# A change to a kernel

A Trainium2 kernel in raw Bass. Each change is traced through the code before it is run; then its result is given, and at the end why.

## The inputs

From the reference program:

~~~python
kernel_name = 'mk_gnn_resnorm_d1_gnn_r32_a475a3'
~~~

The reference program's inputs, by name, type and shape:

~~~text
x: float32 [3125, 128]
src: int32 [53125]
dst: int32 [53125]
edge_attr_64: float32 [53125, 64]
L0_gnn_eps: float32 [3]
L0_gnn_edge_W: float32 [3, 64, 128]
L0_gnn_edge_b: float32 [3, 128]
L0_gnn_W1: float32 [3, 128, 128]
L0_gnn_b1: float32 [3, 128]
L0_gnn_bn_g: float32 [3, 128]
L0_gnn_bn_b: float32 [3, 128]
L0_gnn_bn_mean: float32 [3, 128]
L0_gnn_bn_var: float32 [3, 128]
L0_gnn_W2: float32 [3, 128, 128]
L0_gnn_b2: float32 [3, 128]
L0_gnn_ln_g: float32 [128]
L0_gnn_ln_b: float32 [128]
~~~

## The kernel

This version passes the check below. Parts that the changes do not touch are left out, as marked.

~~~python
import concourse.bass as bass
from concourse import mybir
from contextlib import ExitStack
NODES, FEAT, EDGE_FEAT, LAYERS, EDGES = 3125, 128, 64, 3, 53125
EPS = 1e-5
P = 128
BANK_COLS = 512
QUAD = 4
BLOCK_QUADS = 4
BLOCK_TILES = QUAD * BLOCK_QUADS
BLOCK_EDGES = BLOCK_TILES * P
BODIES = -(-EDGES // (2 * BLOCK_EDGES))
BLOCKS = 2 * BODIES
EDGE_TILES = BLOCKS * BLOCK_TILES
# ... lines 15 to 18 left out
NODE_TILE = -(-NODES // BLOCKS)
NODE_TILES = BLOCKS
NODES_PAD = NODE_TILES * NODE_TILE
SORT_WINDOW = 144
WINDOW = 64
OVERLAP = BANK_COLS - NODE_TILE
GROUP = BANK_COLS // FEAT
GROUPS = -(-NODE_TILES // GROUP)
GROUP_COLS = GROUP * NODE_TILE
B2_PARTS = 3
VECS = 6
SLICES = 25
SLICE = NODES // SLICES
HALF = BLOCK_TILES // 2
FIRST = (0, 1, 2, 3, 5, 6, 8, 9, 11, 13, 14, 16, 17, 19, 21, 22)
SPAN = (3, 4, 4, 5, 4, 5, 5, 5, 5, 4, 5, 4, 5, 4, 3, 3)
SPANS = max(SPAN)
RUNS = (((0, 8), (0, 8), (0, 8), (1, 8), (3, 8)), ((8, 16), (8, 16), (8, 16), (8, 14), (8, 13)))
PAIRS_OF = [sum(b - a for a, b in runs) for runs in RUNS]
PAIRS = max(PAIRS_OF)
CHUNKS = ((0, 8), (8, 14), (14, SLICES))
CHUNK_OF_QUAD = (0, 1, 2, 2)
MIDDLE = 1562
SRT_COLS = LAYERS * FEAT + 2
HOT_COLS = QUAD * (SORT_WINDOW + WINDOW) // 2
# ... lines 44 to 49 stand in the diff
RANK_GROUPS = ((0, 3), (3, 8), (8, BODIES))
RANKS_FROM = {1: 1, 14: 2}
RANK_STEPS = 7
SPLIT_FROM = 32
ATTR_SLOTS = 3
SCAN_PAD = 16
C_MASK, C_FIRST, C_LOW, C_HIGH = 0, 256, 256 + SORT_TILES, 256 + SORT_TILES + SLICES
C_BASE, C_NODE = C_HIGH + SLICES, C_HIGH + SLICES + BODIES
C_COLS = C_NODE + SPANS
def node(l, t):
    return l * NODE_TILES + t + 1
def pair_at(t, k):
    runs = RUNS[t // HALF]
    return sum(b - a for a, b in runs[:k]) + t - runs[k][0]
def constants():
    import numpy as np
    c = np.zeros((P, C_COLS), np.float32)
    c[:, C_MASK:C_MASK + 256] = np.tril(np.ones((BLOCK_TILES, BLOCK_TILES)), -1).reshape(1, -1)
    c[:, C_FIRST:C_FIRST + SORT_TILES] = np.tile(np.array(FIRST) + MIDDLE, BODIES)
    for s in range(SLICES):
        held = [t for t in range(BLOCK_TILES) if FIRST[t] <= s < FIRST[t] + SPAN[t]]
        c[:, C_LOW + s] = held[0] * P
        c[:, C_HIGH + s] = (held[-1] + 1) * P
# ... lines 73 to 75 left out
def build(nc, x, attr, src, dst, dst_first, tabs, edge_w, edge_b, vecs, w1, w2, b2, ln_g, ln_b, tables, srt, ep, relrow, kept, hotrow, out):
# ... lines 77 to 79 left out
    NT = NODE_TILE
    with ExitStack() as ctx:
# ... lines 82 to 92 left out
        z_sum = sb("z_sum", [P, (NODE_TILES - 1) * NT + BANK_COLS])
# ... lines 94 to 99 left out
        zT_all = z_sum[:, 0:NODES_PAD]
# ... lines 101 to 117 left out
        zeros_b = sb("zeros_b", [1, BANK_COLS], bf16)
# ... lines 119 to 128 left out
        iota_i = first_use(BANK_COLS, i32)
        iota_f = sb("iota_f", [P, BANK_COLS])
# ... lines 131 to 143 left out
        bank_i = first_use(BLOCKS * (BLOCK_QUADS + 1), i32).rearrange("p (b k) -> p b k", b=BLOCKS)
        bank_f = first_use(BLOCKS * (BLOCK_QUADS + 1)).rearrange("p (b k) -> p b k", b=BLOCKS)
# ... lines 146 to 150 left out
        meta_u = z_sum[:, 0:2 * SORT_TILES].rearrange("p (c d) -> p c d", d=2)
# ... lines 152 to 158 left out
        relc = z_sum[:, (NODE_TILES - 1) * NT + BANK_COLS - 2 * P:]
# ... lines 160 to 164 left out
        hot_s = sb("hot_s", [P, 2, QUAD * SORT_WINDOW])
        hot_p = sb("hot_p", [P, 2, QUAD * WINDOW])
        hot_stage = sb("hot_stage", [P, BLOCK_QUADS, HOT_COLS], bf16)
        stage_s = region[:, 0:BLOCK_QUADS * QUAD * SRT_COLS].rearrange("p (q t c) -> p q t c", q=BLOCK_QUADS, t=QUAD)
        away = sb("away", [P, HALF * P], f16)
        hot_words = 2 * PAIRS * P // 4
        hots_words = BLOCK_QUADS * HOT_COLS // 2
        hots = early_words[:, 0:hots_words].bitcast(bf16).rearrange("p (q c) -> p q c", q=BLOCK_QUADS)
        hot_g = [words.bitcast(f8).rearrange("p (h e) -> p h e", h=2) for words in
                 (early_words[:, hots_words:hots_words + hot_words], region[:, 0:hot_words])]
        later = early_words[:, hots_words + hot_words:]
        def node_buffer(n):
            at = hot_words + n * TAIL * FEAT
            return region[:, at:at + TAIL * FEAT].rearrange("p (h d) -> p h d", h=TAIL)
        x_first = later[0:NT, 2 * QUAD * FEAT:2 * QUAD * FEAT + 4 * FEAT].rearrange("p (s h d) -> p s h d", s=2, h=2)
        x_eps, norm = node_buffer(0)[0:NT], node_buffer(1)[0:NT]
        zT, hT = node_buffer(2)[:, :, 0:NT], node_buffer(3)[:, :, 0:NT]
        attr_x = sb("attr_x", [P, ATTR_SLOTS, QUAD * P])
        stage_p = terms[:, 0:6, :].rearrange("p (h k) e -> p h (k e)", h=2)
        one_s = xr[:, 0:SORT_TILES * SLICES // 2].bitcast(bf16).rearrange("p (c s) -> p c s", s=SLICES)
        scan = [words[:, 0:BODIES * (SCAN_PAD + SLICES)].rearrange("p (g s) -> p g s", s=SCAN_PAD + SLICES)
                for words in (region, xr[:, SORT_TILES * SLICES // 2:])]
        scratch = z_sum[:, 2 * SORT_TILES:]
        g_pre, g_msgs, g_attr = terms[:, 0:2, :], terms[:, 2:4, :], terms[:, 4:8, :]
        src_t = sb("src_t", [P, BLOCK_QUADS, QUAD], i32)
        onehot_all = region[:, 0:GROUP_COLS]
# ... lines 191 to 202 stand in the diff
            return bank(h)[:, second * P:second * P + NT]
        def tail_y(h):
            return ps[0:NT, h * BANK_COLS + 2 * P:h * BANK_COLS + 2 * P + FEAT]
        def x_part(part, s):
            words = xr if part == 1 else xs
            return words[0:SLICE, :].bitcast(bf16)[:, 2 * s * FEAT + (part < 2):2 * (s + 1) * FEAT:2]
        def even_blocks(columns):
            return columns.rearrange("p (j two t) -> p j two t", two=2, t=BLOCK_TILES)[:, :, 0, :]
        def odd_blocks(columns):
            return columns.rearrange("p (j two t) -> p j two t", two=2, t=BLOCK_TILES)[:, :, 1, :]
        x_loaded = sem("x_loaded")
        xs_loaded = [sem(f"xs_loaded{n}") for n in range(len(CHUNKS))]
        xin_loaded = sem("xin_loaded")
        src_loaded = sem("src_loaded")
        edges_loaded = sem("edges_loaded")
        wf_loaded = sem("wf_loaded")
        weights_loaded = sem("weights_loaded")
        attr_loaded = [sem(f"attr_loaded{n}") for n in range(ATTR_SLOTS)]
        ident_zero = sem("ident_zero")
        iota_made = sem("iota_made")
        consts_ready = sem("consts_ready")
        one_ready = sem("one_ready")
        ranks_filled = sem("ranks_filled")
# ... lines 226 to 240 left out
        relT_filled = sem("relT_filled")
        relT_ready = sem("relT_ready")
# ... lines 243 to 265 left out
        flushed = sem("flushed")
        z_summed = sem("z_summed")
        w1_ready = sem("w1_ready")
        x_eps_ready = sem("x_eps_ready")
        xT_ready = sem("xT_ready")
# ... lines 271 to 328 left out
        def _(sp):
# ... lines 330 to 356 left out
            def store_rel(piece):
                tiles = min(SORT_TILES - piece * P, P)
                sp.wait_ge(relT_ready, piece + 1)
# ... lines 360 to 481 left out
            with sp.Else():
                for n in range(len(CHUNKS)):
                    sp.wait_ge(xs_loaded[n], 16 * len(TABLE_ROWS))
                sp.dma_start(x_in, x[0:NODES_PAD, :].rearrange("(t p) d -> p t d", p=NT)).then_inc(xin_loaded, 16)
                for slot in range(ATTR_SLOTS):
                    sp.wait_ge(attr_loaded[slot], 16)
                with sp.Fori(0, LAYERS) as l:
                    with sp.Fori(0, BLOCKS) as b:
                        for k in range(BLOCK_QUADS):
                            wait_alone(sp, "sp", gg_taken, l * QUADS + b * BLOCK_QUADS + (k + 1))
                            sp.dma_start(g_attr[0:EDGE_FEAT, k, :],
                                         attr[bass.ds(b * EDGE_FEAT, EDGE_FEAT), k * QUAD * P:(k + 1) * QUAD * P]
                                         ).then_inc(gg_loaded[k], 16)
                            sp.dma_start(src_t[:, k, :], src[:, bass.ds(b * BLOCK_TILES + k * QUAD, QUAD)]
                                         ).then_inc(gg_loaded[k], 16)
                for g, ts in enumerate(groups()):
                    sp.wait_ge(out_ready, g + 1)
                    sp.dma_start(out[ts.start * NT:ts.stop * NT, :].rearrange("(t p) d -> p t d", p=NT),
                                 result[:, ts, :]).then_inc(out_stored, 16)
                sp.wait_ge(out_stored, 16 * GROUPS)
        @block.gpsimd
        def _(pool):
            nc.gpsimd.iota(iota_i[:, :], pattern=[[1, BANK_COLS]], base=0, channel_multiplier=0).then_inc(iota_made, 1)
# ... lines 505 to 512 stand in the diff
            nc.gpsimd.affine_select(out=ident[:, :], in_=ident[:, :], compare_op=ALU.not_equal, fill=1.0,
                                    base=0, pattern=[[-1, P]], channel_multiplier=1).then_inc(iota_made, 1)
            def gather(l, source, j, q):
                for t in range(QUAD):
                    c = (2 * j + 1) * BLOCK_TILES + q * QUAD + t
                    pool.indirect_dma_start(
                        rows[:, q, t * FEAT:(t + 1) * FEAT], None, source,
                        bass.IndirectOffsetOnAxis(ap=src_i[:, c:c + 1], axis=0),
                    ).then_inc(gathered[q], 16)
            pool.wait_ge(src_loaded, 16)
            for q in range(BLOCK_QUADS):
                gather(0, x, 0, q)
            pool.wait_ge(flag_ready, 1)
            general = pool.value_load(flag[0:1, 0:1])
            with pool.If(general == 0):
                for j in range(BODIES):
                    for n, (a, _) in enumerate(RANK_GROUPS):
                        if j == a:
                            pool.wait_ge(pos_ready, n + 1)
                    for q in range(BLOCK_QUADS):
                        for t in range(QUAD):
                            if t % 2 == 0:
                                pool.wait_ge(es_taken, half_of(j * BLOCK_QUADS + q + 1, t // 2))
                            c = j * BLOCK_TILES + q * QUAD + t
# ... lines 537 to 547 left out
            with pool.Else():
                for q in range(BLOCK_QUADS):
                    pool.wait_ge(gathered[q], 16 * QUAD)
                for l, source in enumerate([x] + tables):
                    if l >= 1:
                        pool.wait_ge(table_ready, 16 * l)
                    with pool.Fori(0, BLOCKS) as b:
                        for k in range(BLOCK_QUADS):
                            wait_alone(pool, "pool", gg_loaded[k], (b + (1 + l * BLOCKS)) * 32)
# ... lines 557 to 562 left out
        def _(act):
# ... lines 564 to 578 left out
            def staged(j, q):
# ... lines 580 to 585 left out
                for half in range(2):
                    tiles = slice(2 * half, 2 * half + 2)
                    act.wait_ge(es_filled, half_of(n, half))
                    nc.scalar.activation(stage_s[:, q, tiles, 0:LAYERS * FEAT],
                                         ps[:, 0:QUAD * BANK_COLS].rearrange("p (t c) -> p t c", t=QUAD)
# ... lines 591 to 598 left out
            def widen(l, j, q):
# ... lines 600 to 602 left out
                nc.scalar.activation(hot_s[:, q % 2, :], packed[:, 0:QUAD * SORT_WINDOW], ACT.Copy).then_inc(hs_ready, 1)
                wait_alone(act, "act", p_done, l * LAYER_QUADS + j * BLOCK_QUADS + (q + BLOCK_QUADS - 1))
                nc.scalar.activation(hot_p[:, q % 2, :], packed[:, QUAD * SORT_WINDOW:], ACT.Copy).then_inc(hp_ready, 1)
# ... lines 606 to 678 left out
            with act.If(general == 0):
                for j in range(BODIES):
                    if j == REL_BODY:
                        act.wait_ge(relT_filled, 1)
                        nc.scalar.activation(relT[:, 0, :], rel_cols(3), ACT.Copy).then_inc(relT_ready, 1)
                    for q in range(BLOCK_QUADS):
                        staged(j, q)
                def layer(l, final):
# ... lines 687 to 692 left out
                    else:
                        with act.Fori(0, 2) as j:
                            body(l, j, False)
                        with act.Fori(2, BODIES - 1) as j:
# ... lines 697 to 719 left out
            with act.Else():
# ... lines 721 to 723 left out
                with act.Fori(0, LAYERS) as l:
# ... lines 725 to 727 left out
                    with act.Fori(0, BLOCKS) as b:
# ... lines 729 to 734 left out
                    for g, ts in enumerate(groups()):
                        n = (ts.stop - ts.start) * NT
                        ins = nc.scalar.activation(zT_all[:, g * GROUP_COLS:g * GROUP_COLS + n], bank(g, n), ACT.Copy)
                    ins.then_inc(g_step, 1)
                    wait_alone(act, "act", g_step, step + 2)
                    for g, ts in enumerate(groups()):
                        n = (ts.stop - ts.start) * NT
                        ins = nc.scalar.activation(hT_all[:, g * GROUP_COLS:g * GROUP_COLS + n], bank(g, n), ACT.Relu,
# ... lines 743 to 749 left out
                    for n, table in enumerate(tables):
                        with act.If(l == n):
                            act.dma_start(table.rearrange("(t p) d -> p t d", p=NT), x_cur[:, :, :]
                                          ).then_inc(table_ready, 16)
                    act.sem_inc(g_step, 1)
                for g, ts in enumerate(groups()):
                    act.wait_ge(last_var, g + 1)
                    nc.scalar.activation(std[:, ts], mean_var[:, ts, 1], ACT.Sqrt, bias=eps_col[0:NT, :]).then_inc(last_std, 1)
        @block.vector
        def _(dve):
            done = [0]
            def step(ins):
                done[0] += 1
                ins.then_inc(dve_step, 1)
                dve.wait_ge(dve_step, done[0])
            nc.vector.memset(eps_col[:, :], EPS).then_inc(eps_ready, 1)
            nc.vector.memset(ones[:, :], 1.0)
            nc.vector.memset(zeros_b[:, :], 0.0)
            nc.vector.memset(b2_split[:, :, :], 0.0)
            step(nc.vector.memset(ones_b[:, :], 1.0))
            for semaphore, value in ((es_taken, 2), (ep_taken, 2), (ep_stored[0], 16), (ep_stored[1], 16),
                                     (g_filled, BLOCK_QUADS), (s_added, BLOCK_QUADS), (s_done, BLOCK_QUADS),
                                     (p_done, BLOCK_QUADS), (gg_taken, BLOCK_QUADS), (g_used, 1)):
                dve.sem_inc(semaphore, value)
# ... lines 774 to 780 stand in the diff
            step(nc.vector.tensor_copy(sources.rearrange("p (j t) -> p j t", t=BLOCK_TILES), even_blocks(src_i[:, :])))
            nc.vector.tensor_scalar(tri[:, :], iota_f[:, 0:P], part_f[:, :], None, ALU.is_gt)
            step(nc.vector.tensor_scalar(bucket[:, :], sources, 1.0 / SLICES, -0.48, ALU.mult, ALU.add))
            step(nc.vector.tensor_scalar(bucket[:, :], bucket[:, :], MAGIC, None, ALU.add))
            step(nc.vector.tensor_scalar(bucket[:, :], bucket[:, :], MAGIC, None, ALU.subtract))
            step(nc.vector.scalar_tensor_tensor(bucket[:, :], bucket[:, :], -float(SLICES), sources, ALU.mult, ALU.add))
            some_slices = [P, BODIES, QUAD, SLICES]
            for q in range(BLOCK_QUADS):
                tiles = slice(q * QUAD, (q + 1) * QUAD)
                nc.vector.tensor_tensor(
                    one_s.rearrange("p (g t) s -> p g t s", t=BLOCK_TILES)[:, :, tiles, :],
                    iota_f[:, 0:SLICES].unsqueeze(1).unsqueeze(1).to_broadcast(some_slices),
                    bucket[:, :].rearrange("p (g t) -> p g t", t=BLOCK_TILES)[:, :, tiles].unsqueeze(3)
                    .to_broadcast(some_slices), ALU.is_equal).then_inc(one_ready, 1)
            dve.wait_ge(edges_loaded, 48)
            nc.vector.tensor_copy(dst_f[:, :], dst_i[:, :])
            step(nc.vector.tensor_copy(first_f[:, :], first_i[:, :]))
            nc.vector.tensor_tensor(dst_rel[:, :], dst_f[:, :], first_f[:, :], ALU.subtract)
            step(nc.vector.tensor_tensor(col_f[:, :], first_f[:, 0:EDGE_TILES:QUAD], base_i[:, :], ALU.add))
            cols_by_block = col_f[:, :].rearrange("p (j two k) -> p j two k", two=2, k=BLOCK_QUADS)
            nc.vector.tensor_copy(meta_u[:, :, 1].rearrange("p (j t) -> p j t", t=BLOCK_TILES), even_blocks(dst_rel[:, :]))
            nc.vector.tensor_reduce(ends[:, 0:1], even_blocks(dst_rel[:, :]), AX.XY, ALU.max)
            nc.vector.tensor_reduce(ends[:, 1:2], odd_blocks(dst_rel[:, :]), AX.XY, ALU.max)
            nc.vector.tensor_reduce(ends[:, 2:3], dst_rel[:, :], AX.X, ALU.min)
# ... lines 805 to 807 left out
            def same(a, b, part):
# ... lines 809 to 818 left out
                else:
                    step(nc.vector.tensor_reduce(rank[:, a * BLOCK_TILES:b * BLOCK_TILES],
                                                 scratch[:, 0:n * 256].rearrange("p (c u) -> p c u", u=BLOCK_TILES),
                                                 AX.X, ALU.add))
            def places(a, b, part):
# ... lines 824 to 831 left out
                elif part == 1:
                    step(nc.vector.tensor_reduce(pos_f[:, columns], picked.rearrange("p (c s) -> p c s", s=SLICES),
                                                 AX.X, ALU.add))
                elif part == 2:
                    step(nc.vector.tensor_tensor(pos_f[:, columns], pos_f[:, columns], rank[:, columns], ALU.add))
# ... lines 837 to 839 left out
            step(nc.vector.tensor_copy(scan[0][:, :, SCAN_PAD + 1:], bank(1, BODIES * SLICES)
                                       .rearrange("p (g s) -> p g s", s=SLICES)[:, :, 0:SLICES - 1]))
            for n in range(5):
                of, to, back = scan[n % 2], scan[1 - n % 2], SCAN_PAD - 2 ** n
                step(nc.vector.tensor_tensor(to[:, :, SCAN_PAD:], of[:, :, SCAN_PAD:], of[:, :, back:back + SLICES], ALU.add))
            counted = scan[1][:, :, SCAN_PAD:]
            nc.vector.tensor_tensor(starts[:, :, :], bank(0, BODIES * SLICES).rearrange("p (g s) -> p g s", s=SLICES),
                                    tab[:, C_BASE:C_BASE + BODIES].unsqueeze(2).to_broadcast([P, BODIES, SLICES]), ALU.add)
# ... lines 848 to 854 left out
            for n, (limit, compare) in enumerate((
                    (SORT_WINDOW, ALU.is_ge), (WINDOW, ALU.is_ge), (0, ALU.is_lt), (BANK_COLS - SORT_WINDOW, ALU.is_gt),
                    (BANK_COLS - WINDOW, ALU.is_gt), (0, ALU.is_lt), (0, ALU.is_lt), (0, ALU.is_gt))):
                ins = nc.vector.tensor_scalar(misfits[:, n:n + 1], ends[:, n:n + 1], float(limit), None, compare)
            step(ins)
            nc.vector.tensor_reduce(misfit[:, :], misfits[:, :], AX.X, ALU.add).then_inc(misfit_ready, 1)
            step(nc.vector.tensor_tensor(starts[:, :, :], starts[:, :, :], counted, ALU.add))
            dve.wait_ge(misfit_sum, 1)
            nc.vector.tensor_copy(flag[:, :], ps[0:1, 2 * BANK_COLS:2 * BANK_COLS + 1]).then_inc(flag_ready, 1)
            dve.wait_ge(flag_ready, 1)
            general = dve.value_load(flag[0:1, 0:1])
            def columns_of_windows():
                step(nc.vector.tensor_copy(bank_f[:, :, :], bank_i[:, :, :]))
                step(nc.vector.tensor_tensor(bank_f[:, :, 0:BLOCK_QUADS], bank_f[:, :, 0:BLOCK_QUADS],
                                             col_f[:, :].rearrange("p (b k) -> p b k", k=BLOCK_QUADS), ALU.add))
# ... lines 870 to 872 left out
            def normalisation():
# ... lines 874 to 879 left out
                step(nc.vector.tensor_tensor(bn_bias[:, :], bn_bias[:, :], vec[:, :, 2], ALU.add))
                step(nc.vector.tensor_scalar(eps1[:, :], vec[:, :, 5], 1.0, None, ALU.add))
            def bias_part(n):
                left = b2_rows if n == 0 else b2_rest
                step(nc.vector.tensor_copy(b2_part[:, :, :], left[:, :, :]))
                step(nc.vector.scalar_tensor_tensor(b2_split[:, :, :], b2_part[:, :, :], ident[0:B2_PARTS, n:n + 1],
                                                    b2_split[:, :, :], ALU.mult, ALU.add))
                step(nc.vector.tensor_tensor(b2_rest[:, :, :], left[:, :, :], b2_part[:, :, :], ALU.subtract))
            def staged(n):
                shape = [P, 2, LAYERS, FEAT]
                dve.wait_ge(ep_stored[n % 2], 16 * (n // 2 + 1))
                for half in range(2):
                    tiles = slice(2 * half, 2 * half + 2)
                    dve.wait_ge(ep_filled, half_of(n, half))
                    nc.vector.tensor_tensor(
                        stage_p[:, n % 2, :].rearrange("p (l t d) -> p t l d", l=LAYERS, t=QUAD)[:, tiles],
                        ps[:, BLOCK_QUADS * BANK_COLS:8 * BANK_COLS].rearrange("p (t c) -> p t c", t=QUAD)
                        [:, tiles, 0:LAYERS * FEAT].rearrange("p t (l d) -> p t l d", l=LAYERS),
                        eb_all[:, :, :].unsqueeze(1).to_broadcast(shape), ALU.add).then_inc(ep_taken, 1)
            def hots_of(g, first=0, stop=BLOCK_QUADS):
# ... lines 900 to 903 left out
                for at, window, relative in (
                        (0, SORT_WINDOW, meta_s[:, g * BLOCK_TILES:(g + 1) * BLOCK_TILES, 1]),
                        (QUAD * SORT_WINDOW, WINDOW,
# ... lines 907 to 922 left out
            def split_x(l, chunks=range(len(CHUNKS)), steps=range(3)):
# ... lines 924 to 926 left out
                def biased(n):
# ... lines 928 to 931 left out
                    nc.vector.tensor_tensor(blocks, blocks, eb_all[0:SLICE, bass.ds(l, 1), :].to_broadcast(shape),
                                            ALU.add).then_inc(x_biased, 1)
# ... lines 934 to 960 left out
                    a, b = RUNS[h][k]
                    at = pair_at(a, k) * P
                    ins = nc.vector.tensor_scalar(
                        hot_g[j % 2][:, h, at:at + (b - a) * P], relB[:, j % 2, h, (a - h * HALF) * P:(b - h * HALF) * P],
                        tab[:, C_NODE + k:C_NODE + k + 1], None, ALU.is_equal, saturate=False)
                if j == 0 and stop == SPANS:
                    ins.then_inc(hot_here[j % 2][h], 16)
                elif stop == SPANS - 1:
                    ins.then_inc(hot_here[j % 2][h], 8)
            def quad(l, j, q):
                return l * LAYER_QUADS + j * BLOCK_QUADS + q
            def add_s(l, j, q):
                dve.wait_ge(es_loaded[q], (l * BODIES + (j + 1)) * 16)
                dve.wait_ge(g_filled, quad(l, j, q) + (BLOCK_QUADS + 1))
                nc.vector.tensor_tensor(terms[:, q, :], bank(q), terms[:, q, :], ALU.add).then_inc(s_added, 1)
            def add_p(l, j, q):
                mine = terms[:, BLOCK_QUADS + q, :]
                dve.wait_ge(epl_loaded[q], (l * BODIES + (j + 1)) * 16)
                dve.wait_ge(gathered[q], (l * BODIES + (j + 1)) * (16 * QUAD))
                nc.vector.tensor_tensor(mine, rows[:, q, :], mine, ALU.add).then_inc(p_added, 1)
            def flush(l, j, h, first=False):
                s = j * 2 + h
                if not first:
# ... lines 984 to 997 stand in the diff
                nc.vector.tensor_tensor(zT[:, h, :], zh(h, 0), z_sum[:, bass.ds((t + 1) * NT, NT)],
                                        ALU.add).then_inc(z_ready, 1)
            def node_stats(l, t, h, upto, y=y_cols):
                dve.wait_ge(y_ready, node(l, upto))
                nc.vector.bn_stats(stats[:, h, :], y(h)).then_inc(stats_ready, 1)
                wait_alone(dve, "dve", stats_ready, node(l, t))
                nc.vector.bn_aggr(mean_var[:, h, :], stats[:, h, :]).then_inc(var_ready, 1)
            def node_norm(l, t, h, upto, y=y_cols):
                dve.wait_ge(std_ready, node(l, t))
                nc.vector.reciprocal(rstd[:, h:h + 1], std[:, h:h + 1]).then_inc(rstd_ready, 1)
                dve.wait_ge(var_ready, node(l, t))
                nc.vector.scalar_tensor_tensor(norm[:, h, :], y(h), mean_var[:, h, 0:1], g_rows[0:NT, :],
                                               ALU.subtract, ALU.mult).then_inc(rstd_ready, 1)
                dve.wait_ge(rstd_ready, node(l, t) * 2)
                nc.vector.scalar_tensor_tensor(norm[:, h, :], norm[:, h, :], rstd[:, h:h + 1], b_rows[0:NT, :],
                                               ALU.mult, ALU.add).then_inc(norm_ready, 1)
            def final_sum(t, h, loaded, slot):
                dve.wait_ge(x_first_loaded[slot], loaded)
                dve.wait_ge(norm_ready, node(LAYERS - 1, t))
                nc.vector.scalar_tensor_tensor(one(x_cur, t), norm[:, h, :], 0.0, x_first[:, slot, h % 2, :],
                                               ALU.max, ALU.add).then_inc(fin_added, 1)
                dve.wait_ge(fin_added, t + 1)
                nc.vector.bn_stats(stats[:, TAIL + h, :], one(x_cur, t)).then_inc(fin_stats, 1)
# ... lines 1021 to 1029 left out
            def body(l, j, flushes, nodes, builds, last=False, final=None, visit=None):
# ... lines 1031 to 1038 left out
                if builds and j == 2:
                    dve.wait_ge(relT_filled, 2)
                    nc.vector.tensor_copy(relT[0:SORT_TILES - P, 1, :], rel_cols(7)[0:SORT_TILES - P]).then_inc(relT_ready, 1)
# ... lines 1042 to 1077 left out
            with dve.If(general == 0):
# ... lines 1079 to 1083 left out
                for n in range(LAYER_QUADS):
                    staged(n)
                    for start, group in RANKS_FROM.items():
                        if start <= n < start + 3:
                            same(*RANK_GROUPS[group], n - start)
                        elif start + 3 <= n < start + RANK_STEPS:
                            places(*RANK_GROUPS[group], n - start - 3)
                    if n == 8:
                        columns_of_windows()
                        normalisation()
                    if 9 <= n < 9 + B2_PARTS:
                        bias_part(n - 9)
                    g, piece = divmod(n - 2 - 2 * BLOCK_QUADS, BLOCK_QUADS)
                    if g >= 0 and piece < 3:
                        hots_of(g, (0, 1, 3)[piece], (1, 3, 4)[piece])
                        if (g + 1) * BLOCK_TILES == P and piece == 0:
                            turn_rel(0)
                    if SPLIT_FROM <= n < SPLIT_FROM + 3 * len(CHUNKS):
                        split_x(0, [(n - SPLIT_FROM) // 3], [(n - SPLIT_FROM) % 3])
                    if n == 46:
                        build_hots(0, 0, 0, 2)
                    if n == 47:
                        build_hots(0, 0, 2)
                    if n == 49:
                        build_hots(0, 1, 0, 2)
# ... lines 1109 to 1116 stand in the diff
                    first = NODE_TILES - TAIL
                    node_sum(l, first, 0, first, True, tail_zh)
                    flush(l, BODIES - 1, 0)
                    node_sum(l, first + 1, 1, first + 1, True, tail_zh)
                    flush(l, BODIES - 1, 1)
                    for h in range(2, TAIL):
                        node_sum(l, first + h, h, first + h, True, tail_zh)
                    def summed(h):
                        if final:
                            j = BODIES + h // 2
                            final_sum(first + h, h, 16 * (j // 2), j % 2)
                    if final:
                        for h in range(2):
                            final_norm(first - 2 + h, h)
                    node_stats(l, first, 0, first, tail_y)
                    for h in range(1, TAIL):
                        node_stats(l, first + h, h, first + h, tail_y)
                        node_norm(l, first + h - 1, h - 1, None, tail_y)
                        summed(h - 1)
                    node_norm(l, first + TAIL - 1, TAIL - 1, None, tail_y)
                    summed(TAIL - 1)
                    if final:
                        for h in range(TAIL):
                            final_norm(first + h, h)
                add_s(0, 0, 0)
                add_p(0, 0, 0)
                for j in range(BODIES):
                    body(0, j, "first" if j == 1 else j > 1, j > 1, True, last=j == BODIES - 1)
                nodes_at_end(0)
                for l in range(1, LAYERS):
                    split_x(l)
                    add_s(l, 0, 0)
                    add_p(l, 0, 0)
# ... lines 1150 to 1156 stand in the diff
                    else:
                        for j in range(2, BODIES):
                            body(l, j, True, True, False, last=j == BODIES - 1, final="first" if j == 2 else "later",
                                 visit=(j % 2, 16 * (j // 2)))
                        nodes_at_end(l, True)
            with dve.Else():
                done[0] = before_branch
                columns_of_windows()
                normalisation()
                for n in range(B2_PARTS):
                    bias_part(n)
                dve.sem_inc(tables_ready, 1)
                with dve.Fori(0, LAYERS) as l:
                    with dve.Fori(0, BLOCKS) as b:
                        for k in range(BLOCK_QUADS):
                            q = l * QUADS + b * BLOCK_QUADS + k
                            dve.wait_ge(gg_filled, q + 1)
                            dve.wait_ge(gg_rows[k], (l * BLOCKS + (b + 1)) * (16 * QUAD))
                            nc.vector.tensor_tensor(g_pre[:, k % 2, :], bank(7), rows[:, k, :],
                                                    ALU.add).then_inc(gg_taken, 1)
                            for j in range(QUAD):
                                for g in range(GROUPS):
                                    dve.wait_ge(g_used, (q * QUAD + j) * GROUPS + (g + 1))
                                    nc.vector.tensor_scalar(
                                        onehot_all, iota_f[:, 0:GROUP_COLS], float(g * GROUP_COLS),
                                        dst_f[:, bass.ds(b * BLOCK_TILES + (k * QUAD + j), 1)],
                                        ALU.add, ALU.is_equal).then_inc(g_hot, 1)
                    at = l * 6
                    dve.wait_ge(g_step, at + 4)
                    for g, ts in enumerate(groups()):
                        for t in range(ts.start, ts.stop):
                            c = g * BANK_COLS + (t - ts.start) * FEAT
                            ins = nc.vector.bn_stats(stats[:, t, :], ps[0:NT, c:c + FEAT])
# ... lines 1190 to 1196 left out
                    for g, ts in enumerate(groups()):
                        for t in range(ts.start, ts.stop):
                            c = g * BANK_COLS + (t - ts.start) * FEAT
                            ins = nc.vector.scalar_tensor_tensor(
                                result[:, t, :], ps[0:NT, c:c + FEAT], mean_var[:, t, 0:1], g_rows[0:NT, :],
# ... lines 1202 to 1205 left out
                    for t in range(NODE_TILES):
                        ins = nc.vector.scalar_tensor_tensor(
                            result[:, t, :], result[:, t, :], rstd[:, t:t + 1], b_rows[0:NT, :], ALU.mult, ALU.add)
# ... lines 1209 to 1216 left out
                def last_stats(ts):
                    ending(nc.vector.tensor_tensor(x_in[:, ts, :], x_in[:, ts, :], x_cur[:, ts, :], ALU.add))
# ... lines 1219 to 1237 left out
        def _(pe):
            for t in range(BLOCK_TILES):
                if t % QUAD == 0:
                    pe.wait_ge(one_ready, t // QUAD + 1)
                for b, weights in enumerate((tri, ones_b)):
                    ins = nc.tensor.matmul(bank(b, BODIES * SLICES).rearrange("p (g s) -> p g s", s=SLICES), weights[:, :],
# ... lines 1244 to 1247 left out
            nc.tensor.matmul(ps[0:1, 2 * BANK_COLS:2 * BANK_COLS + 1], misfit[:, :], ones[:, :], start=True,
# ... lines 1249 to 1251 left out
            def staged(j, q):
# ... lines 1253 to 1255 left out
                for half in range(2):
                    pe.wait_ge(es_taken, half_of(n, half))
                    pe.wait_ge(ep_taken, half_of(n, half))
                    for t in range(2 * half, 2 * half + 2):
                        cut = slice(t * P, (t + 1) * P)
                        of_s = nc.tensor.matmul(bank(t, width), attr_x[0:EDGE_FEAT, slot, cut], wf[0:EDGE_FEAT, :],
                                                start=True, stop=True, skip_group_check=True)
                        of_p = nc.tensor.matmul(bank(BLOCK_QUADS + t, width), attr_x[EDGE_FEAT:P, slot, cut],
                                                wf[EDGE_FEAT:P, :], start=True, stop=True, skip_group_check=True)
                    of_s.then_inc(es_filled, 1)
                    of_p.then_inc(ep_filled, 1)
            def gather(l, j, q):
                v, h = l * BODIES + j, q // 2
                pe.wait_ge(hot_here[v % 2][h], (v // 2 + 1) * 16)
                if j == 0:
                    pe.wait_ge(x_split, l * len(CHUNKS) + CHUNK_OF_QUAD[q] + 1)
                pe.wait_ge(s_added, v * BLOCK_QUADS + q + 1)
                for t in range(q * QUAD, (q + 1) * QUAD):
                    c = (t % QUAD) * FEAT
                    for k in range(SPAN[t]):
                        at = pair_at(t, k) * P
                        for part in range(3):
                            ins = nc.tensor.matmul(bank(q)[:, c:c + FEAT], hot_g[v % 2][0:SLICE, h, at:at + P],
                                                   x_part(part, FIRST[t] + k), start=k == 0 and part == 0,
# ... lines 1280 to 1286 stand in the diff
                pe.wait_ge(s_relu, v * BLOCK_QUADS + q + 1)
                for t in range(QUAD):
                    ins = nc.tensor.matmul(ps[:, bass.ds(col, SORT_WINDOW)], terms[:, q, t * FEAT:(t + 1) * FEAT],
                                           hot_s[:, q % 2, t * SORT_WINDOW:(t + 1) * SORT_WINDOW], start=False, stop=False,
                                           skip_group_check=True)
                ins.then_inc(s_done, 1)
            def scatter_p(l, j, q, col):
                v = l * BODIES + j
                pe.wait_ge(hp_ready, v * BLOCK_QUADS + q + 1)
                pe.wait_ge(p_relu, v * BLOCK_QUADS + q + 1)
                for t in range(QUAD):
                    ins = nc.tensor.matmul(ps[:, bass.ds(col, WINDOW)],
                                           terms[:, BLOCK_QUADS + q, t * FEAT:(t + 1) * FEAT],
                                           hot_p[:, q % 2, t * WINDOW:(t + 1) * WINDOW], start=False, stop=False,
                                           skip_group_check=True)
                ins.then_inc(p_done, 1)
            def transposed(l, t, h, zh=zh_cols):
                pe.wait_ge(x_eps_ready, node(l, t))
                nc.tensor.matmul(zh(h, 0), x_eps[:, h, :], ident[0:NT, 0:NT],
                                 start=True, stop=True, skip_group_check=True).then_inc(xT_ready, 1)
            def hidden(l, t, h, upto, zh=zh_cols):
                pe.wait_ge(w1_ready, l + 1)
                pe.wait_ge(z_ready, node(l, upto))
                nc.tensor.matmul(zh(h, 1), w1_cur[:, :], zT[:, h, :],
                                 start=True, stop=True, skip_group_check=True).then_inc(h_ready, 1)
            def output(l, t, h, upto, y=y_cols):
                pe.wait_ge(hT_ready, node(l, upto))
                nc.tensor.matmul(y(h), ones_b[0:B2_PARTS, 0:NT], b2_split[:, l, :], start=True, stop=False,
                                 skip_group_check=True)
                nc.tensor.matmul(y(h), hT[:, h, :], w2_all[:, l, :],
                                 start=False, stop=True, skip_group_check=True).then_inc(y_ready, 1)
            def turn_rel(piece, b):
                pe.wait_ge(relc_ready, piece + 1)
                nc.tensor.matmul(rel_cols(b), relc[:, piece * P:(piece + 1) * P], ident[:, :], start=True, stop=True,
                                 skip_group_check=True).then_inc(relT_filled, 1)
            def body(l, j):
                nodes, last = j >= 2, j == BODIES - 1
                a, b = (j * 2 - 4, 0), (j * 2 - 3, 1)
                first = NODE_TILES - TAIL
                def column(k):
# ... lines 1327 to 1333 stand in the diff
                gather(l, j, 2)
                cleared(l, j * 2)
                col = column(0)
                scatter_s(l, j, 0, col)
                cleared(l, j * 2 + 1)
                scatter_p(l, j, 0, column(1))
                gather(l, j, 3)
                if nodes:
                    hidden(l, *a, b[0])
                    hidden(l, *b, b[0])
                scatter_s(l, j, 1, col)
# ... lines 1345 to 1352 stand in the diff
                scatter_s(l, j, 2, col)
                scatter_p(l, j, 2, column(3))
                if not last:
                    gather(l, j + 1, 1)
                else:
                    pe.wait_ge(s_added, (l + 1) * LAYER_QUADS + BLOCK_QUADS)
                    for h in range(TAIL):
                        transposed(l, first + h, h, tail_zh)
                scatter_s(l, j, 3, col)
                scatter_p(l, j, 3, column(4))
                if l == 0 and j == 1:
                    turn_rel(1, 7)
                if last:
                    for h in range(TAIL):
                        hidden(l, first + h, h, first + h, tail_zh)
                    for h in range(TAIL):
                        output(l, first + h, h, first + h, tail_y)
            with pe.If(general == 0):
                pe.wait_ge(wf_loaded, 16)
                for j in range(BODIES):
                    if j == REL_BODY:
                        pe.wait_ge(es_taken, half_of(REL_BODY * BLOCK_QUADS, 1))
                        turn_rel(0, 3)
                        pe.wait_ge(relT_ready, 1)
# ... lines 1377 to 1387 left out
            with pe.Else():
                pe.wait_ge(tables_ready, 1)
                with pe.Fori(0, LAYERS) as l:
                    pe.wait_ge(x_eps_ready, l + 1)
                    for g, ts in enumerate(groups()):
                        for t in range(ts.start, ts.stop):
                            c = g * BANK_COLS + (t - ts.start) * NT
                            nc.tensor.matmul(ps[:, c:c + NT], result[:, t, :], ident[0:NT, 0:NT],
                                             start=t == ts.start, stop=False, skip_group_check=True)
                    with pe.Fori(0, BLOCKS) as b:
                        for k in range(BLOCK_QUADS):
                            q = l * QUADS + b * BLOCK_QUADS + k
                            pe.wait_ge(gg_loaded[k], (l * BLOCKS + (b + 1)) * 32)
                            wait_alone(pe, "pe", gg_taken, q + BLOCK_QUADS)
                            for j in range(QUAD):
                                nc.tensor.matmul(bank(7)[:, j * FEAT:(j + 1) * FEAT], ones_b[0:B2_PARTS, :],
                                                 b2_split[:, bass.ds(l + LAYERS, 1), :].rearrange("p a d -> p (a d)"),
                                                 start=True, stop=False, skip_group_check=True)
                                ins = nc.tensor.matmul(bank(7)[:, j * FEAT:(j + 1) * FEAT],
# ... lines 1407 to 1410 left out
                            for j in range(QUAD):
                                for g in range(GROUPS):
                                    pe.wait_ge(g_hot, (q * QUAD + j) * GROUPS + (g + 1))
                                    nc.tensor.matmul(bank(g, GROUP_COLS), g_msgs[:, k % 2, j * FEAT:(j + 1) * FEAT],
# ... lines 1415 to 1421 left out
                    for g, ts in enumerate(groups()):
                        n = (ts.stop - ts.start) * NT
                        ins = nc.tensor.matmul(bank(g, n), w1_cur[:, :], zT_all[:, g * GROUP_COLS:g * GROUP_COLS + n],
# ... lines 1425 to 1427 left out
                    for g, ts in enumerate(groups()):
                        n = ts.stop - ts.start
                        nc.tensor.matmul(ps[0:NT, g * BANK_COLS:g * BANK_COLS + n * FEAT], ones_b[0:B2_PARTS, 0:NT],
                                         b2_split[:, bass.ds(l, 1), :].to_broadcast([B2_PARTS, n, FEAT]),
                                         start=True, stop=False, skip_group_check=True)
                        for t in range(ts.start, ts.stop):
                            c = g * BANK_COLS + (t - ts.start) * FEAT
                            ins = nc.tensor.matmul(ps[0:NT, c:c + FEAT], hT_all[:, t * NT:(t + 1) * NT], one(w2_all, l),
                                                   start=False, stop=t == ts.stop - 1, skip_group_check=True)
                    ins.then_inc(g_step, 1)
def kernel(**inputs):
# ... lines 1439 to 1458 left out
    arrays = {
        "x": pad(inputs["x"], NODES_PAD),
        "attr": attr.reshape(BLOCKS, BLOCK_TILES * P, EDGE_FEAT).transpose(0, 2, 1).reshape(-1, BLOCK_TILES * P),
# ... lines 1462 to 1489 left out
~~~

## The check

Each version is built for the chip and then run in the instruction-level simulator with its race detector on. The run must end, and the outputs must be finite and agree with the reference within bounds. A version can fail by a data race, a semaphore race, a deadlock, NaN or inf, wrong values, a read of memory that it has not written, or a refusal by the build. The simulator fills memory that was never written with NaN and refuses most reads of bytes that still belong to an earlier tile.

## Change 1, to the kernel above

~~~diff
--- before.py
+++ after.py
@@ -44,6 +44,7 @@
 EARLY_NODES = 20
 TABLE_ROWS = ((0, 96), (96, 112), (112, SLICE))
 TAIL = 4
+Z_BANKS = 3
 REL_BODY = 10
 VISITS = LAYERS * BODIES
 MAGIC = 12582912.0
@@ -191,12 +192,12 @@
         ps = ctx.enter_context(nc.psum_tensor("ps", [P, 8 * BANK_COLS], f32))
         def bank(b, n=BANK_COLS):
             return ps[:, b * BANK_COLS:b * BANK_COLS + n]
-        def z_bank(h):
-            return bank(BLOCK_QUADS + h)
+        def z_bank(b):
+            return bank(BLOCK_QUADS + b % Z_BANKS)
         def zh_cols(h, second):
-            return bank(6)[:, second * 256 + h * P:second * 256 + h * P + NT]
+            return bank(7)[:, h * P:h * P + NT]
         def y_cols(h):
-            return ps[0:NT, 7 * BANK_COLS + h * FEAT:7 * BANK_COLS + (h + 1) * FEAT]
+            return ps[0:NT, 7 * BANK_COLS + (2 + h) * FEAT:7 * BANK_COLS + (3 + h) * FEAT]
         def rel_cols(b):
             return bank(b)[:, BANK_COLS - P:]
         def tail_zh(h, second):
@@ -505,8 +506,11 @@
             nc.gpsimd.iota(part_i[:, :], pattern=[[0, 1]], base=0, channel_multiplier=1).then_inc(iota_made, 1)
             nc.gpsimd.iota(base_i[:, :], pattern=[[-NT, BLOCKS], [0, BLOCK_QUADS]], base=NT,
                            channel_multiplier=0).then_inc(iota_made, 1)
-            nc.gpsimd.iota(bank_i[:, :, :].rearrange("p (i h) k -> p i h k", h=2),
-                           pattern=[[0, BODIES], [BANK_COLS, 2], [0, BLOCK_QUADS + 1]],
+            whole = BLOCKS // Z_BANKS * Z_BANKS
+            nc.gpsimd.iota(bank_i[:, 0:whole, :].rearrange("p (i h) k -> p i h k", h=Z_BANKS),
+                           pattern=[[0, whole // Z_BANKS], [BANK_COLS, Z_BANKS], [0, BLOCK_QUADS + 1]],
+                           base=BLOCK_QUADS * BANK_COLS, channel_multiplier=0).then_inc(iota_made, 1)
+            nc.gpsimd.iota(bank_i[:, whole:, :], pattern=[[BANK_COLS, BLOCKS - whole], [0, BLOCK_QUADS + 1]],
                            base=BLOCK_QUADS * BANK_COLS, channel_multiplier=0).then_inc(iota_made, 1)
             nc.gpsimd.memset(ident[:, :], 0.0).then_inc(ident_zero, 1)
             pool.wait_ge(ident_zero, 1)
@@ -774,7 +778,7 @@
             for words in scan:
                 nc.vector.memset(words[:, :, 0:SCAN_PAD + 1], 0.0)
             dve.wait_ge(src_loaded, 16)
-            dve.wait_ge(iota_made, 5)
+            dve.wait_ge(iota_made, 6)
             sources = meta_u[:, :, 0]
             nc.vector.tensor_copy(part_f[:, :], part_i[:, :])
             nc.vector.tensor_copy(iota_f[:, :], iota_i[:, :])
@@ -984,14 +988,14 @@
                     dve.wait_ge(z_summed, l * BLOCKS + s)
                 dve.wait_ge((s_done, p_done)[h], quad(l, j, BLOCK_QUADS) + BLOCK_QUADS)
                 if first:
-                    nc.vector.tensor_copy(z_sum[:, 0:BANK_COLS], z_bank(h)).then_inc(z_summed, 1)
+                    nc.vector.tensor_copy(z_sum[:, 0:BANK_COLS], z_bank(s)).then_inc(z_summed, 1)
                 else:
                     nc.vector.tensor_tensor(z_sum[:, bass.ds(s * NT, OVERLAP)], z_sum[:, bass.ds(s * NT, OVERLAP)],
-                                            z_bank(h)[:, 0:OVERLAP], ALU.add)
+                                            z_bank(s)[:, 0:OVERLAP], ALU.add)
                     nc.vector.tensor_copy(z_sum[:, bass.ds(s * NT + OVERLAP, NT)],
-                                          z_bank(h)[:, OVERLAP:]).then_inc(z_summed, 1)
+                                          z_bank(s)[:, OVERLAP:]).then_inc(z_summed, 1)
                 dve.wait_ge(z_summed, l * BLOCKS + (s + 1))
-                nc.vector.memset(z_bank(h), 0.0).then_inc(flushed, 1)
+                nc.vector.memset(z_bank(s), 0.0).then_inc(flushed, 1)
             def node_sum(l, t, h, upto, tail=False, zh=zh_cols):
                 dve.wait_ge(z_summed, l * BLOCKS + (min(t + 2, BLOCKS) if tail else t + 2))
                 dve.wait_ge(xT_ready, node(l, upto))
@@ -1109,8 +1113,8 @@
                     if n == 51:
                         build_hots(0, 1, 2)
                 dve.wait_ge(ep_taken, half_of(LAYER_QUADS, 1))
-                for h in range(2):
-                    nc.vector.memset(z_bank(h), 0.0).then_inc(flushed, 1)
+                for b in range(Z_BANKS):
+                    nc.vector.memset(z_bank(b), 0.0).then_inc(flushed, 1)
                 hots_of(BODIES - 3, 3)
                 dve.sem_inc(tables_ready, 1)
                 def nodes_at_end(l, final=False):
@@ -1150,7 +1154,7 @@
                     body(l, 0, False, False, False)
                     body(l, 1, "first", False, False)
                     if l < LAYERS - 1:
-                        with dve.Fori(2, BODIES - 1) as j:
+                        for j in range(2, BODIES - 1):
                             body(l, j, True, True, False)
                         body(l, BODIES - 1, True, True, False, last=True)
                         nodes_at_end(l)
@@ -1280,7 +1284,7 @@
                                                    stop=k == SPAN[t] - 1 and part == 2, skip_group_check=True)
                 ins.then_inc(g_filled, 1)
             def cleared(l, b):
-                pe.wait_ge(flushed, l * BLOCKS + b + 1)
+                pe.wait_ge(flushed, l * BLOCKS + (b + 1 if l == 0 or b >= Z_BANKS else Z_BANKS))
             def scatter_s(l, j, q, col):
                 v = l * BODIES + j
                 pe.wait_ge(hs_ready, v * BLOCK_QUADS + q + 1)
@@ -1327,7 +1331,9 @@
                     return nc.values_load_multi_w_load_instructions(
                         col_i[0:1, j, k:k + 1],
                         engines=[mybir.EngineType.PE], min_val=0,
-                        max_val=(BLOCK_QUADS + 2) * BANK_COLS - (WINDOW if k else SORT_WINDOW))[1][0]
+                        max_val=(BLOCK_QUADS + Z_BANKS) * BANK_COLS - (WINDOW if k else SORT_WINDOW))[1][0]
+                if l == 0 and j == 2:
+                    pe.wait_ge(relT_ready, 2)
                 if nodes:
                     transposed(l, *a)
                     transposed(l, *b)
@@ -1345,8 +1351,6 @@
                 scatter_p(l, j, 1, column(2))
                 if not last:
                     gather(l, j + 1, 0)
-                if l == 0 and j == 2:
-                    pe.wait_ge(relT_ready, 2)
                 if nodes:
                     output(l, *a, b[0])
                     output(l, *b, b[0])
~~~

### Trace

1. Hunks in order.
- Adds `Z_BANKS = 3`.
- `z_bank(b)` becomes bank 4 + b % 3. `zh_cols` moves from bank 6 to bank 7 columns h*128 and ignores `second`. `y_cols` moves to bank 7 columns (2+h)*128.
- `bank_i` is filled by two iotas.
- The DVE wait on `iota_made` goes from 5 to 6.
- `flush` uses `z_bank(s)` instead of `z_bank(h)`.
- The initial memsets of the z banks go from two to three, each adding 1 to `flushed`.
- The middle layer's `dve.Fori` becomes a Python loop.
- `cleared` gets a new threshold.
- `max_val` of the column load grows by one bank, and the `relT_ready` wait moves from before `output` to before `transposed` in body (0, 2).

2. Sizes. 53125 / 4096 rounds up to BODIES = 13, so BLOCKS = 26, NODE_TILE = 121 and OVERLAP = 391. `whole` is 24. The first iota covers [P, 8, 3, 5] with pattern counts 8, 3, 5, and the second covers [P, 2, 5] with counts 2, 5. Block 0 gets 2048, block 1 gets 2560, block 2 gets 3072, block 3 gets 2048 again. Block 23 gets 3072, block 24 gets 2048 and block 25 gets 2560. That equals (4 + s % 3) * 512 for every block, so PE's column and DVE's `z_bank(s)` name the same bank. The fill of `bank_f` from `bank_i` is printed; the making of `col_i` is left out and unchanged.

3. Is 6 the right count for `iota_made`? The increments are `iota_i`, `part_i`, `base_i`, two for `bank_i`, and the `affine_select`: six, against five before. The DVE waits for the total, so all eight Q7 cores' shares are complete. All six come from one engine, and a full total can be met only by all of them. This closes.

4. Column bound. The largest column for the S window is in bank 6: 3072 + 512 - 144 = 3440, and `max_val` is 7 * 512 - 144 = 3440. For P it is 3584 - 64 = 3520. Both agree, and no window reaches bank 7.

5. `flushed` in layer 0. The initial memsets give 3, in order banks 4, 5, 6. Block 0 waits for 1, block 1 for 2, block 2 for 3. Block 3 waits for 4, which is the flush of block 0, the previous user of bank 4. Block 25 waits for 26 = 3 + 23, the flush of block 22, and 22 % 3 = 25 % 3 = 1. This closes.

6. Layers 1 and 2. Each layer adds 26, because `nodes_at_end` flushes blocks 24 and 25. At the start of layer 1 the total is 29. Blocks 0 to 2 wait for 26 + 3 = 29, so all three banks, last used by 24, 25 and 23, are clear. Block 3 waits for 30, the flush of block 0 of layer 1. Could the 29 deadlock? PE reaches it in body (1, 0) after all scatters of layer 0. The DVE flushes blocks 24 and 25 after `s_done` and `p_done` of body 12, in code that precedes its body (1, 0). No cycle is visible there.

7. Bits and contents of bank 6. The staged P matmuls leave stale data in banks 4 to 7. The DVE waits for `ep_taken` at the last half before the memsets, so bank 6 is free of them. The scatters use `start=False`. The Trainium skill's PSUM page says that a zero seed is right whether the bit is set or clear, so the new bank accumulates correctly. The old zh matmuls with `start=True` no longer touch bank 6; otherwise they would have cleared its bits.

8. The DVE loop. `s % 3` picks a Python slice, so `s` must be a number. Layer 0 and the last layer already use `range`, and the middle layer now does. `nc.vector.memset(z_bank(b), 0.0)` uses integers too. `bass.ds(s * NT, ...)` with integers was already traced in layer 0. PE's body tests `j >= 2` and `l == 0 and j == 2` in Python. Closed as far as printed; lines 1377 to 1387 are left out.

9. zh sharing one region per h. `transposed` writes columns 0:121 and 128:249. `node_sum` reads them after `xT_ready` up to b. `hidden` overwrites them after `z_ready` up to b, so both reads are done. ACT makes hT from them, and `output` waits for `hT_ready` up to b. The next body's `transposed` follows those waits in PE order, so it cannot overwrite before the hT read. The byte reuse closes.

10. Bits in bank 7. `transposed` and `hidden` are single matmuls with `start=True`. The only accumulation is `output`: two adjacent matmuls, with no other start in bank 7 between them. `output(b)` starts after `output(a)` is whole. Clearing bits leaves data alone, so y of a survives. This closes.

11. Bank sharing of y and zh. y and zh were in banks 7 and 6; now both are in 7. Can `transposed` for body j+1 write while the DVE still reads y of body j in `node_norm`? The PSUM page calls such an overlap a collision even at other columns. PE's explicit gate is `x_eps_ready` for the next node, besides the waits at the end of body j. Who signals `x_eps_ready`, and after which waits, is in ACT lines that are left out, as is the DVE order in lines 1042 to 1077. The older rule that `output` follows the norm reads through `z_ready` does not protect `transposed`. This stays open; the printed lines do not show an unordered pair.

12. rel in bank 7. `turn_rel(1, 7)` writes columns 384:512 at the end of body (0, 1). y of h = 1 now holds those columns, and zh shares the bank. The wait for `relT_ready` 2 now precedes the first `transposed`, so the DVE copy is finished before any other write. Does it deadlock? The DVE copy waits only for `relT_filled` 2, which PE gives before body 2. It would hang if the DVE had a `node_sum` of body 2, or an add of quad 2, ahead of the copy. The copy stands near the top of DVE's `body`, after eight lines that are left out. `add_s` of quad 1 and the flush of body 1 need only PE work already issued. No printed line puts a later dependency first.

13. Tail and the general branch. `tail_zh` and `tail_y` use banks 0 to 3 and do not meet banks 4 to 7. The Else branch does not use `z_bank`, `zh_cols` or `y_cols`, and its lines are untouched.

14. Weighing. Banks, counts, bounds and accumulation bits all agree. Two risks rest on omitted lines: a bank 7 collision between the next transpose and the norm's read of y, and a hang if DVE orders `node_sum` before its rel copy. The riskiest new access is `transposed` into bank 7; its bytes are closed by the `hT_ready` wait in `output` and its rel neighbour by the moved `relT_ready` wait. The forecast is a pass, with a bank conflict as the main alternative.

Verdict before the run: it passes the check (chance of passing: 57 in 100).

### Result

The version passed the check. It also gave the right result on a Trainium2 chip.

## Why change 1 passed

A near version failed with a data race:

~~~text
PsumBankConflict: PSUM bank conflict (core 0): DVE READ(ps) and the earlier PE WRITE(ps) both use PSUM bank 7, partitions 0-31, and nothing orders them: the earlier instruction is PE instruction #1030 and engine DVE is only synchronized with PE instructions through #1028.
Prior Instruction I-12968 :  PE Matmult wait:S[x_eps_ready]>=2 out=[dt.float32@ps_set+3712:[[4096, 128], [1, 121]]] in=[dt.float32@ident_set:[[128, 121], [1, 121]], dt.float32@region_set+2432:[[6176, 121], [1, 128]]] start_tensor_calc=True stop_tensor_calc=True tile_size=(128, 128) tile_position=(0, 0)  update:S[xT_ready]++1
[cut]
~~~

From that version to this one:

~~~diff
--- before.py
+++ after.py
@@ -1333,4 +1333,6 @@
                         engines=[mybir.EngineType.PE], min_val=0,
                         max_val=(BLOCK_QUADS + Z_BANKS) * BANK_COLS - (WINDOW if k else SORT_WINDOW))[1][0]
+                if l == 0 and j == 2:
+                    pe.wait_ge(relT_ready, 2)
                 if nodes:
                     transposed(l, *a)
@@ -1350,6 +1352,4 @@
                 if not last:
                     gather(l, j + 1, 0)
-                if l == 0 and j == 2:
-                    pe.wait_ge(relT_ready, 2)
                 if nodes:
                     output(l, *a, b[0])
~~~

The tightest place is bank 7. `zh_cols` moves there, and `turn_rel(1, 7)` has just left `rel_cols(7)` there for a DVE copy, `nc.vector.tensor_copy(relT[0:SORT_TILES - P, 1, :], rel_cols(7)[0:SORT_TILES - P]).then_inc(relT_ready, 1)`. The columns differ: zh takes 0:121 and 128:249, rel takes 384:512. The Trainium skill's PSUM page states the rule that decides: two engines on one bank and quadrant collide even at disjoint columns.

In the passing version `pe.wait_ge(relT_ready, 2)` stands before the first `transposed`, so the copy is over before PE writes bank 7 again.

The near version kept that wait before `output`. Its message names PE #1030, with `wait:S[x_eps_ready]>=2` and output offset 3712. Since 3712 = 7 * 512 + 128 and `node(0, 1)` = 2, this is `transposed` for h = 1 in body (0, 2). DVE was synchronized with PE only through #1028. The printed part of the message does not name the DVE read, but the code points to the rel copy: the two versions differ only in where that wait stands, and in PE's order the instruction two before #1030 is `turn_rel(1, 7)`, whose `relT_filled` is what the copy waits for.

In the kernel before the change zh lay in bank 6, so the wait before `output`, the next writer of bank 7, was enough.

The trace in hindsight. The forecast was right. Step 12 decided it: the wait "now precedes the first `transposed`, so the DVE copy is finished before any other write", which is what the near version's message bears out.

Recounted: six `iota_made` increments, limits 3440 and 3520, `flushed` 29 after layer 0 and 26 before block 25.

Step 11 left open a collision between the next `transposed` and the read of y; its order rests on left-out ACT and DVE lines, and the run shows no such conflict. Step 12's doubt about a hang and step 8's PE loop also rested on left-out lines; the run ended, which settles both. Step 14 chose a pass with those still open.

To carry over. When a buffer moves into a PSUM bank that another engine still reads, check that each reader's completion wait stands before the first new write to that bank, even where the columns are disjoint.
